# A change to a kernel

A Trainium2 kernel in raw Bass. Each change is traced through the code before it is run; then its result is given, and at the end why.

## The inputs

From the reference program:

~~~python
kernel_name = 'mk_vit_tower_d1_tok_img768_r4_f0a727'
~~~

The reference program's inputs, by name, type and shape:

~~~text
x: float32 [64, 3, 224, 224]
L0_tok_W_lin: float32 [192, 768]
L0_tok_b_lin: float32 [192]
L0_tok_cls_token: float32 [1, 192]
L0_attn_qkv_weight: float32 [576, 192]
L0_attn_proj_weight: float32 [192, 192]
L0_ffn_gate_weight: float32 [8, 192]
L0_ffn_gate_bias: float32 [8]
L0_ffn_w1: float32 [8, 128, 192]
L0_ffn_w2: float32 [8, 192, 128]
L0_ffn_w3: float32 [8, 128, 192]
L0_ffn_sw1: float32 [128, 192]
L0_ffn_sw2: float32 [192, 128]
L0_ffn_sw3: float32 [128, 192]
~~~

## The kernel

This version passes the check below. Parts that the changes do not touch are left out, as marked.

~~~python
from contextlib import ExitStack
import concourse.bass as bass
from concourse import mybir
F32 = mybir.dt.float32
F16 = mybir.dt.float16
ACT = mybir.ActivationFunctionType
ALU = mybir.AluOpType
AX = mybir.AxisListType
IMAGES = 64
CHANNELS, SIDE, GRID = 3, 224, 14
PS = SIDE // GRID
PATCHES = GRID * GRID
TOKENS = PATCHES + 1
PCHUNKS = CHANNELS * PS * PS // 128
TR = 99
SLOTS = 2 * TR
KEYS = (TR - 1, TR)
C = 192
# ... lines 19 to 30 stand in the diff
TOTAL = IMAGES * TOKENS
LANES = 4
GT = 128 * LANES
FULL = TOTAL // GT
REST = (TOTAL - FULL * GT) // LANES
# ... lines 36 to 45 stand in the diff
    eng.sem_inc(settled, 1)
class Index:
    def __init__(self, i, c, unroll=UNROLL, limit=IMAGES):
        self.i, self.c, self.unroll, self.limit = i, c, unroll, limit
    def back(self, d):
        return Index(self.i, self.c - d, self.unroll, self.limit)
    @property
    def known(self):
        return isinstance(self.i, int)
    def active(self):
        return not self.known or 0 <= self.unroll * self.i + self.c < self.limit
    def times(self, per, plus=0):
# ... lines 58 to 63 stand in the diff
              ident, before4, before8, out):
    hidden_dram = nc.dram_tensor("hidden_dram", [IMAGES, TOKENS, C], F32).ap()
    with ExitStack() as ctx:
        def sb(name, shape, dt=F32):
            return ctx.enter_context(nc.sbuf_tensor(name, shape, dt))
        def sem(name):
            return ctx.enter_context(nc.semaphore(name))
        with ExitStack():
            def stage(name, shape):
# ... lines 73 to 86 stand in the diff
            bef8 = sb("bef8", [128, EXPERTS, EXPERTS])
            eps = sb("eps", [128, 1])
            minus_half = sb("minus_half", [128, LANES])
            eps_qk = sb("eps_qk", [128, 1])
            lin_f = stage("lin_f", [128, PCHUNKS, C])
            qkv_f = stage("qkv_f", [KC, 2, 3 * C])
            proj_f = stage("proj_f", [KC, 2, C])
            gate_f = stage("gate_f", [KC, 2, EXPERTS])
# ... lines 95 to 108 stand in the diff
            h_lnvar = sb("h_lnvar", [TR, 2])
            xnorm = sb("xnorm", [TR, 2, C])
            xT_hi = sb("xT_hi", [KC, 2, SLOTS], F16)
            xT_lo = sb("xT_lo", [KC, 2, SLOTS], F16)
            qk_sq = sb("qk_sq", [TR, 2 * HEADS, D])
# ... lines 114 to 126 stand in the diff
            onT_lo = sb("onT_lo", [KC, 2, SLOTS], F16)
            h2 = [sb(f"h2{p}", [TR, 2, C]) for p in range(2)]
            w_loaded = [sem(f"w_loaded{n}") for n in range(len(weights))]
            consts_loaded = sem("consts_loaded")
            w_centred = sem("w_centred")
            w_hi_done = sem("w_hi_done")
            w_lo_done = sem("w_lo_done")
            consts_set = sem("consts_set")
            v_zeroed = sem("v_zeroed")
            with nc.Block() as block:
                @block.sync
                def _(sp):
                    for n, (f, _, _, dram) in enumerate(weights):
                        sp.dma_start(f[:], dram).then_inc(w_loaded[n], 16)
                    for tile, dram in others:
                        sp.dma_start(tile[:], dram).then_inc(consts_loaded, 16)
                    sp.wait_ge(consts_loaded, 16 * len(others))
                @block.scalar
# ... lines 145 to 158 stand in the diff
                    dve.wait_ge(w_centred, 2)
                    dve.tensor_scalar(qk_mean[:], qk_mean[:], 1.0 / D, None, ALU.mult).then_inc(w_lo_done, 1)
                    dve.wait_ge(w_lo_done, 1)
                    for k in range(2):
                        qk = qkv_f[:, k, 0:2 * C].rearrange("p (h d) -> p h d", d=D)
                        mean = qk_mean[:, k, :].unsqueeze(2).broadcast_to([KC, 2 * HEADS, D])
                        last = dve.tensor_tensor(qk, qk, mean, ALU.subtract)
                    last.then_inc(w_centred, 1)
                    for n, (f, hi, lo, _) in enumerate(weights):
                        dve.wait_ge(w_hi_done, n + 1)
                        dve.scalar_tensor_tensor(out=lo[:], in0=f[:], scalar=SW, in1=hi[:],
                                                 op0=ALU.mult, op1=ALU.subtract).then_inc(w_lo_done, 1)
                @block.gpsimd
                def _(pool):
                    pool.memset(eps[:], EPS)
# ... lines 174 to 237 stand in the diff
                for c in range(UNROLL):
                    step(Index(i, c))
            for k in range(IMAGES, IMAGES + 5):
                step(Index(0, k))
        block = ctx.enter_context(nc.Block())
# ... lines 243 to 254 stand in the diff
                image = hidden_dram[n.times(1)]
                sp.dma_start(image[1:TOKENS].rearrange("(t p) c -> p t c", t=2),
                             h2[p][0:TR - 1, :, :]).then_inc(h2_out[p], 16)
                sp.dma_start(image[0:1], h2[p][TR - 1:TR, 1, :]).then_inc(h2_out[p], 16)
            def step(k):
                if k.active():
                    load(k)
                if k.back(5).active():
                    store(k.back(5))
# ... lines 264 to 267 left out
        def _(pe):
            def products(outs, lhs, rhs, chunks):
                (lhs_hi, lhs_lo), (rhs_hi, rhs_lo) = lhs, rhs
                for k in range(chunks):
                    pe.matmul(outs, lhs_hi(k), rhs_hi(k), start=(k == 0), stop=False)
# ... lines 273 to 289 stand in the diff
                    for k in range(2):
                        last = pe.transpose(feat[:, k, t * TR:(t + 1) * TR], src[:, t, k * KC:(k + 1) * KC],
                                            id32[0:TR, 0:TR])
                last.then_inc(done, 1)
            def from_xT(outs, t, cols):
# ... lines 295 to 297 left out
            def qk(n, t):
                if t == 0:
                    pe.wait_ge(xThi_done, n.times(1, 1))
                    pe.wait_ge(xTlo_done, n.times(1, 1))
                if reached(n.times(2, t)):
                    pe.wait_ge(qknorm_done, n.times(2, t))
                from_xT(ps_qk[0:TR, 0:2 * C], t, slice(0, 2 * C)).then_inc(qk_done, 1)
            def values(n, embedded):
                if embedded.active():
                    pe.wait_ge(h_done, embedded.times(1, 1))
                for t in range(2):
                    last = from_xT(hid[:, t, :], t, slice(2 * C, 3 * C))
# ... lines 310 to 355 stand in the diff
                pe.wait_ge(onTlo_done, n.times(1, 1))
                for t in range(2):
                    s = slice(t * TR, (t + 1) * TR)
                    last = products(tok[:, t, :], (lambda k: onT_hi[:, k, s], lambda k: onT_lo[:, k, s]),
                                    (lambda k: proj_hi[:, k, :], lambda k: proj_lo[:, k, :]), 2)
# ... lines 361 to 415 stand in the diff
                    act.wait_ge(v_done, n.times(1))
                act.activation(xT_hi[:], x_feat, ACT.Copy, scale=SX).then_inc(xThi_done, 1)
            def square(n, t):
                act.wait_ge(qk_done, n.times(2, t + 1))
                if reached(n.times(2, t)):
                    act.wait_ge(qkvar_done, n.times(2, t))
                act.activation(qk_sq[:], qk_ps, ACT.Square, scale=1.0 / SS).then_inc(sq_done, 1)
            def h_rstds(n):
                act.wait_ge(mv_done, n.times(2, 2))
                act.activation(h_lnvar[:], meanvar[:, :, 1], ACT.Ln, bias=eps[0:TR]).then_inc(hln_done, 1)
                act.wait_ge(hln_done, n.times(1, 1))
                act.activation(h_rstd[:], h_lnvar[:], ACT.Exp, scale=-0.5).then_inc(hrstd_done, 1)
            def qk_rstds(n, t):
                act.wait_ge(qkvar_done, n.times(2, t + 1))
                act.activation(qk_lnvar[:], qk_var[:], ACT.Ln, bias=eps_qk[0:TR],
                               scale=(SS / SQ) ** 2 / D).then_inc(qkln_done, 1)
                act.wait_ge(qkln_done, n.times(2, t + 1))
                act.activation(qk_rstd[:], qk_lnvar[:], ACT.Exp, scale=-0.5).then_inc(qkrstd_done, 1)
# ... lines 434 to 457 stand in the diff
                if reached(n.times(1)):
                    act.wait_ge(proj_done, n.times(1))
# ... lines 460 to 510 stand in the diff
                dve.wait_ge(stats_done, n.times(2, 2))
                settle(dve, settled)
                for t in range(2):
                    dve.bn_aggr(meanvar[:, t, :], stats[:, t, :]).then_inc(mv_done, 1)
            def norm_hidden(n):
                dve.wait_ge(hrstd_done, n.times(1, 1))
# ... lines 517 to 523 stand in the diff
                dve.wait_ge(xThi_done, n.times(1, 1))
                dve.scalar_tensor_tensor(out=xT_lo[:], in0=x_feat, scalar=SX, in1=xT_hi[:],
                                         op0=ALU.mult, op1=ALU.subtract).then_inc(xTlo_done, 1)
            def qk_variance(n, t):
                dve.wait_ge(sq_done, n.times(2, t + 1))
# ... lines 529 to 557 stand in the diff
                if reached(n.times(QUADS, -QUADS)):
                    dve.wait_ge(av_done, n.times(QUADS, -QUADS))
                own = v[p][:].rearrange("p t h e -> p (t h) e")[:, :, 0:D]
                dve.tensor_scalar(own, ps_hid[0:TR, 0:2 * C].rearrange("p (h d) -> p h d", d=D), 1.0 / SS, None,
                                  ALU.mult).then_inc(v_set, 1)
            def o_out(n, t):
# ... lines 564 to 571 left out
            def onT_out(n):
                dve.wait_ge(onThi_done, n.times(1, 1))
                dve.scalar_tensor_tensor(out=onT_lo[:], in0=o_feat, scalar=SX, in1=onT_hi[:],
                                         op0=ALU.mult, op1=ALU.subtract).then_inc(onTlo_done, 1)
            def residual(n):
                p = n.mod(2)
# ... lines 578 to 635 stand in the diff
    with ExitStack() as ctx:
        def ps(name, shape, dt=F32):
            return ctx.enter_context(nc.psum_tensor(name, shape, dt))
        T, E, G = LANES, EXPERTS, EGROUPS
        hin = [sb(f"hin{p}", [128, T, C]) for p in range(2)]
# ... lines 641 to 686 left out
        GROUPS_B = FULL + 1
# ... lines 688 to 691 left out
        def part(dram, g):
# ... lines 693 to 695 left out
        def run(fori, body):
# ... lines 697 to 705 left out
        block = ctx.enter_context(nc.Block())
        @block.sync
        def _(sp):
# ... lines 709 to 727 left out
        def _(pe):
            def transposes(g):
                R = rows_of(g)
# ... lines 731 to 733 left out
                for k in range(2):
                    for t in range(T):
                        last = pe.transpose(ps_x[k][0:KC, t * R:(t + 1) * R], bnorm[0:R, t, k * KC:(k + 1) * KC],
                                            id32[0:R, 0:R])
                last.then_inc(yT_done, 1)
            def gate(g):
# ... lines 740 to 742 left out
                for t in range(T):
                    s = slice(t * R, (t + 1) * R)
                    dst = ps_x[0][0:R, t * E:(t + 1) * E]
                    for k in range(2):
                        pe.matmul(dst, yT_hi[p][:, k, s], gate_hi[:, k, :], start=(k == 0), stop=False)
                        pe.matmul(dst, yT_hi[p][:, k, s], gate_lo[:, k, :], start=False, stop=False)
                        last = pe.matmul(dst, yT_lo[p][:, k, s], gate_hi[:, k, :], start=False, stop=(k == 1))
                last.then_inc(gate_done, 1)
            def inner_products(g, e):
# ... lines 752 to 757 left out
                for w, bank in ((0, ps_h1[b]), (1, ps_h3[b])):
                    for k in range(2):
# ... lines 760 to 762 left out
                        last = pe.matmul(bank[:, 0:N], w13_lo[:, k, e, w, :], yT_hi[p][:, k, 0:N],
# ... lines 764 to 799 left out
        def _(act):
# ... lines 801 to 806 left out
            def gate_out(g):
                R = rows_of(g)
# ... lines 809 to 986 left out
        def _(pool):
            settled = sem("pool_settled_b")
            def rstds(g):
                R = rows_of(g)
# ... lines 991 to 1008 left out
    xp = np.zeros((IMAGES, 128, PCHUNKS, SLOTS), np.float32)
# ... lines 1010 to 1014 left out
    bias_cls = np.empty((TR, 2, C), np.float32)
# ... lines 1016 to 1021 left out
    gate_bias = np.empty((128, LANES, EXPERTS), np.float32)
# ... lines 1023 to 1038 left out
~~~

## The check

Each version is built for the chip and then run in the instruction-level simulator with its race detector on. The run must end, and the outputs must be finite and agree with the reference within bounds. A version can fail by a data race, a semaphore race, a deadlock, NaN or inf, wrong values, a read of memory that it has not written, or a refusal by the build. The simulator fills memory that was never written with NaN and refuses most reads of bytes that still belong to an earlier tile. The race detector takes semaphore waits and drains, with what follows from them, as order. Queue order serves between TensorE's matmuls and transposes, except in the row-tile case below; on another engine it does not order a compute instruction's write after an earlier compute instruction's read, whatever the distance. It also counts as data races, when nothing orders them, two engines on one PSUM bank and 32-partition quadrant, reads included; two matmuls from different row tiles of one tiling mode into one bank and quadrant; and two Pool instructions in which different Q7 cores both read or both write the same 16 partitions, the cores being counted from each operand's start partition. A wait on an engine's compute instruction covers its earlier compute instructions. Most reads of SBUF or PSUM bytes last written under another tensor's name are refused, padding included.

## Change 1, to the kernel above

~~~diff
--- before.py
+++ after.py
@@ -19,12 +19,10 @@
 KC = C // 2
 HEADS, D = 12, 16
 PAIRS = HEADS // 2
-GROUPS = 2 * PAIRS
-QB = 64
 QUAD = 4
 QUADS = HEADS // QUAD
+QB = 32
 VB = 32
-RING = 8
 EXPERTS, INTER = 8, 128
 NE = EXPERTS + 1
 EGROUPS = 4
@@ -36,10 +34,12 @@
 SX = 64.0
 SW = 256.0
 SS = SX * SW
+SV = 16.0
 SQ = 16.0
 SA = 64.0
 EPS = 1e-5
-UNROLL = 4
+UNROLL = 8
+HB = 8
 def reached(value):
     return not isinstance(value, int) or value > 0
 def settle(eng, settled):
@@ -58,6 +58,8 @@
         return self.i * (self.unroll * per) + (self.c * per + plus)
     def halves(self, per, plus=0):
         return self.i * (self.unroll // 2 * per) + (self.c // 2 * per + plus)
+    def quarters(self, per, plus=0):
+        return self.i * (self.unroll // 4 * per) + (self.c // 4 * per + plus)
     def mod(self, m):
         return self.c % m
 def vit_layer(nc, xp, w_lin, bias_cls, w_qkv, w_proj, w_gate, gate_bias, w13, w2,
@@ -73,14 +75,12 @@
                 return sb(name, shape)
             def split_pair(name, shape):
                 return sb(name + "_hi", shape, F16), sb(name + "_lo", shape, F16)
-            lin_hi, lin_lo = split_pair("lin", [128, PCHUNKS, C])
             qkv_hi, qkv_lo = split_pair("qkv", [KC, 2, 3 * C])
             proj_hi, proj_lo = split_pair("proj", [KC, 2, C])
             gate_hi, gate_lo = split_pair("gate", [KC, 2, EXPERTS])
             w13_hi, w13_lo = split_pair("w13", [KC, 2, NE, 2, INTER])
             w2_hi, w2_lo = split_pair("w2", [INTER, NE, C])
             id32 = sb("id32", [128, 128])
-            id16 = sb("id16", [128, 128], F16)
             biascls = sb("biascls", [TR, 2, C])
             gbias = sb("gbias", [128, LANES, EXPERTS])
             bef4 = sb("bef4", [128, EGROUPS, EGROUPS])
@@ -95,14 +95,12 @@
             w13_f = stage("w13_f", [KC, 2, NE, 2, INTER])
             w2_f = stage("w2_f", [INTER, NE, C])
             qk_mean = stage("qk_mean", [KC, 2, 2 * HEADS])
-            weights = [(lin_f, lin_hi, lin_lo, w_lin), (qkv_f, qkv_hi, qkv_lo, w_qkv),
+            weights = [(qkv_f, qkv_hi, qkv_lo, w_qkv),
                        (proj_f, proj_hi, proj_lo, w_proj), (gate_f, gate_hi, gate_lo, w_gate),
                        (w13_f, w13_hi, w13_lo, w13), (w2_f, w2_hi, w2_lo, w2)]
-            others = [(id32, ident), (biascls, bias_cls), (gbias, gate_bias), (bef4, before4), (bef8, before8)]
-            xin = [sb(f"xin{p}", [128, PCHUNKS, SLOTS]) for p in range(2)]
-            x_hi = [sb(f"x_hi{p}", [128, PCHUNKS, SLOTS], F16) for p in range(2)]
-            x_lo = [sb(f"x_lo{p}", [128, PCHUNKS, SLOTS], F16) for p in range(2)]
-            h = [sb(f"h{p}", [TR, 2, C]) for p in range(4)]
+            others = [(lin_f, w_lin), (id32, ident), (biascls, bias_cls), (gbias, gate_bias), (bef4, before4), (bef8, before8)]
+            xin = [sb(f"xin{p}", [128, PCHUNKS, SLOTS]) for p in range(4)]
+            h = [sb(f"h{p}", [TR, 2, C]) for p in range(HB)]
             stats = sb("stats", [TR, 2, 6])
             meanvar = sb("meanvar", [TR, 2, 2])
             h_rstd = sb("h_rstd", [TR, 2])
@@ -114,13 +112,12 @@
             qk_var = sb("qk_var", [TR, 2 * HEADS])
             qk_lnvar = sb("qk_lnvar", [TR, 2 * HEADS])
             qk_rstd = sb("qk_rstd", [TR, 2 * HEADS])
-            qk_norm = [sb(f"qk_norm{t}", [TR, 2 * HEADS, D]) for t in range(2)]
-            qk_split = [sb(f"qk_split{t}", [TR, 2 * HEADS, QB], F16) for t in range(2)]
-            qT = [sb(f"qT{p}", [128, PAIRS, SLOTS], F16) for p in range(2)]
-            kT = [[sb(f"kT{p}{hh}", [128, PAIRS, SLOTS], F16) for hh in range(2)] for p in range(2)]
+            qk_norm = [sb(f"qk_norm{t}", [TR, 2 * HEADS, QB]) for t in range(2)]
+            qT = [sb(f"qT{p}", [128, QUADS, SLOTS]) for p in range(2)]
+            kT = [sb(f"kT{p}", [128, QUADS, SLOTS]) for p in range(2)]
             v = [sb(f"v{p}", [TR, 2, HEADS, VB]) for p in range(2)]
-            prob = [sb(f"prob{r}", [TR, 2, SLOTS]) for r in range(RING)]
-            oT = sb("oT", [128, QUADS, SLOTS])
+            prob = [sb(f"prob{q}", [TR, QUAD, 2, SLOTS]) for q in range(QUADS)]
+            oT = [sb(f"oT{p}", [128, QUADS, SLOTS]) for p in range(2)]
             o_rden = sb("o_rden", [TR, 2, HEADS])
             o_norm = sb("o_norm", [TR, 2, C])
             onT_hi = sb("onT_hi", [KC, 2, SLOTS], F16)
@@ -145,14 +142,12 @@
                 def _(act):
                     for n, (f, hi, _, _) in enumerate(weights):
                         act.wait_ge(w_loaded[n], 16)
-                        if n == 1:
+                        if n == 0:
                             act.wait_ge(w_centred, 3)
                         act.activation(hi[:], f[:], ACT.Copy, scale=SW).then_inc(w_hi_done, 1)
-                    act.wait_ge(consts_loaded, 16 * len(others))
-                    act.activation(id16[:], id32[:], ACT.Copy).then_inc(consts_set, 1)
                 @block.vector
                 def _(dve):
-                    dve.wait_ge(w_loaded[1], 16)
+                    dve.wait_ge(w_loaded[0], 16)
                     for k in range(2):
                         qk = qkv_f[:, k, 0:2 * C].rearrange("p (h d) -> p h d", d=D)
                         dve.tensor_reduce(qk_mean[:, k, :], qk, AX.X, ALU.add).then_inc(w_centred, 1)
@@ -174,64 +169,57 @@
                     pool.memset(minus_half[:], -0.5)
                     pool.memset(eps_qk[:], (SS / SQ) ** 2 * EPS)
                     for t in range(2):
-                        pool.memset(qk_split[t][:], 0.0)
+                        pool.memset(qk_norm[t][:], 0.0)
                     for p in range(2):
-                        for hh in range(2):
-                            pool.memset(kT[p][hh][:], 0.0)
                         pool.memset(v[p][:], 0.0).then_inc(v_zeroed, 1)
                     pool.wait_ge(v_zeroed, 2)
                     for p in range(2):
                         last = pool.memset(v[p][:].rearrange("p t h e -> p (t h) e")[:, :, D:D + 1], 1.0)
                     last.then_inc(consts_set, 1)
-                    pool.wait_ge(consts_set, 2)
+                    pool.wait_ge(consts_set, 1)
         phase_a(nc, xp, hidden_dram, sem, locals())
         phase_b(nc, hidden_dram, out, sem, sb, locals())
 def phase_a(nc, xp, hidden_dram, sem, bufs):
-    (lin_hi, lin_lo, qkv_hi, qkv_lo, proj_hi, proj_lo, id32, id16, biascls, eps, eps_qk, xin, x_hi, x_lo,
+    (lin_f, qkv_hi, qkv_lo, proj_hi, proj_lo, id32, biascls, eps, eps_qk, xin,
      h, stats, meanvar, h_rstd, h_lnvar, xnorm, xT_hi, xT_lo, qk_sq, qk_var, qk_lnvar, qk_rstd,
-     qk_norm, qk_split, qT, kT, v, prob, oT, o_rden, o_norm, onT_hi, onT_lo, h2) = (
+     qk_norm, qT, kT, v, prob, oT, o_rden, o_norm, onT_hi, onT_lo, h2) = (
         bufs[n] for n in (
-            "lin_hi lin_lo qkv_hi qkv_lo proj_hi proj_lo id32 id16 biascls eps eps_qk xin x_hi x_lo "
+            "lin_f qkv_hi qkv_lo proj_hi proj_lo id32 biascls eps eps_qk xin "
             "h stats meanvar h_rstd h_lnvar xnorm xT_hi xT_lo qk_sq qk_var qk_lnvar qk_rstd "
-            "qk_norm qk_split qT kT v prob oT o_rden o_norm onT_hi onT_lo h2").split())
+            "qk_norm qT kT v prob oT o_rden o_norm onT_hi onT_lo h2").split())
     with ExitStack() as ctx:
         def ps(name, shape, dt=F32):
             return ctx.enter_context(nc.psum_tensor(name, shape, dt))
         ps_hid = ps("ps_hid", [128, 512])
-        ps_tr = ps("ps_tr", [128, 512])
         ps_qk = ps("ps_qk", [128, 512])
-        ps_qkT = ps("ps_qkT", [128, 1024], F16)
-        ps_sc = [ps(f"ps_sc{b}", [128, 512]) for b in range(2)]
-        ps_o = [ps(f"ps_o{t}", [128, 512]) for t in range(2)]
+        ps_mix = ps("ps_mix", [128, 512])
+        ps_o = ps("ps_o", [128, 512])
+        ps_sc = ps("ps_sc", [128, QUAD, 512])
         hid = ps_hid[0:TR, 0:2 * C].rearrange("p (t c) -> p t c", t=2)
-        tok = ps_tr[0:TR, 0:2 * C].rearrange("p (t c) -> p t c", t=2)
-        o_feat = ps_tr[0:KC, 0:2 * SLOTS].rearrange("p (k s) -> p k s", k=2)
         x_feat = ps_qk[0:KC, 0:2 * SLOTS].rearrange("p (k s) -> p k s", k=2)
         qk_ps = ps_qk[0:TR, 0:2 * C].rearrange("p (h d) -> p h d", d=D)
-        TRP = TR + 1
-        qkT_ps = ps_qkT[:, 0:PAIRS * TRP].rearrange("p (b s) -> p b s", s=TRP)
-        sc = [b[:, 0:2 * SLOTS].rearrange("p (h s) -> p h s", h=2) for b in ps_sc]
-        o_quad = [ps_o[q // 2][:, (q % 2) * SLOTS:(q % 2 + 1) * SLOTS] for q in range(QUADS)]
-        o_tok = ps_tr[0:TR, 0:QUADS * 128].rearrange("p (h e) -> p h e", e=VB)
-        x_in = [sem(f"x_in{p}") for p in range(2)]
+        qkT_ps = ps_mix[:, 0:QUADS * TR].rearrange("p (b s) -> p b s", s=TR)
+        o_feat = ps_mix[0:KC, 0:2 * SLOTS].rearrange("p (k s) -> p k s", k=2)
+        o_tok = ps_mix[0:TR, 0:QUADS * 128].rearrange("p (h e) -> p h e", e=VB)
+        tok = ps_mix[0:TR, 0:2 * C].rearrange("p (t c) -> p t c", t=2)
+        sc = ps_sc[0:TR, :, 0:2 * SLOTS].rearrange("p h (m s) -> p h m s", m=2)
+        o_quad = ps_o[:, 0:SLOTS]
+        x_in = [sem(f"x_in{p}") for p in range(4)]
         h2_out = [sem(f"h2_out{p}") for p in range(2)]
         hid_done, xT_done, qk_done, v_done = sem("hid_done"), sem("xT_done"), sem("qk_done"), sem("v_done")
         qkT_done, sc_done, av_done = sem("qkT_done"), sem("sc_done"), sem("av_done")
         otok_done, onT_done, proj_done = sem("otok_done"), sem("onT_done"), sem("proj_done")
-        xhi_done, xThi_done, sq_done, exp_done = sem("xhi_done"), sem("xThi_done"), sem("sq_done"), sem("exp_done")
+        xThi_done, sq_done, exp_done = sem("xThi_done"), sem("sq_done"), sem("exp_done")
         qkT_out, v_set, oT_out, onThi_done = sem("qkT_out"), sem("v_set"), sem("oT_out"), sem("onThi_done")
-        xlo_done, h_done, stats_done, mv_done = sem("xlo_done"), sem("h_done"), sem("stats_done"), sem("mv_done")
+        h_done, stats_done, mv_done = sem("h_done"), sem("stats_done"), sem("mv_done")
         xnorm_done, xTlo_done, qkvar_done, qknorm_done = (
             sem("xnorm_done"), sem("xTlo_done"), sem("qkvar_done"), sem("qknorm_done"))
         rden_done, onorm_done, onTlo_done, h2_done = (
             sem("rden_done"), sem("onorm_done"), sem("onTlo_done"), sem("h2_done"))
-        hln_done, hrstd_done, qkln_done, qkrstd_done, qkhi_done = (
-            sem("hln_done"), sem("hrstd_done"), sem("qkln_done"), sem("qkrstd_done"), sem("qkhi_done"))
-        qksplit_done = sem("qksplit_done")
-        def ring(n, j):
-            return (n.mod(2) * GROUPS + j) % RING
+        hln_done, hrstd_done, qkln_done, qkrstd_done = (
+            sem("hln_done"), sem("hrstd_done"), sem("qkln_done"), sem("qkrstd_done"))
         def run(fori, step):
-            first = 2
+            first = 1
             for k in range(first * UNROLL):
                 step(Index(0, k))
             with fori(first, IMAGES // UNROLL) as i:
@@ -243,12 +231,10 @@
         @block.sync
         def _(sp):
             def load(n):
-                p = n.mod(2)
-                if reached(n.times(1, -1)):
-                    sp.wait_ge(xhi_done, n.times(1, -1))
-                if reached(n.times(1, -1)):
-                    sp.wait_ge(xlo_done, n.times(1, -1))
-                sp.dma_start(xin[p][:], xp[n.times(1)]).then_inc(x_in[p], 16)
+                q = n.mod(4)
+                if reached(n.times(1, -3)):
+                    sp.wait_ge(hid_done, n.times(1, -3))
+                sp.dma_start(xin[q][:], xp[n.times(1)]).then_inc(x_in[q], 16)
             def store(n):
                 p = n.mod(2)
                 sp.wait_ge(h2_done, n.times(1, 1))
@@ -273,17 +259,19 @@
                     pe.matmul(outs, lhs_hi(k), rhs_lo(k), start=False, stop=False)
                     last = pe.matmul(outs, lhs_lo(k), rhs_hi(k), start=False, stop=(k == chunks - 1))
                 return last
-            def embed(n, t):
-                p, s = n.mod(2), slice(t * TR, (t + 1) * TR)
-                if t == 0:
-                    pe.wait_ge(xhi_done, n.times(1, 1))
-                    pe.wait_ge(xlo_done, n.times(1, 1))
+            def embed(n, part):
+                q = n.mod(4)
+                if part == 0:
+                    pe.wait_ge(x_in[q], n.quarters(16, 16))
+                    if reached(n.times(1)):
+                        pe.wait_ge(h_done, n.times(1))
                     if reached(n.times(1, -1)):
                         pe.wait_ge(v_set, n.times(1, -1))
-                last = products(hid[:, t, :],
-                                (lambda k: x_hi[p][:, k, s], lambda k: x_lo[p][:, k, s]),
-                                (lambda k: lin_hi[:, k, :], lambda k: lin_lo[:, k, :]), PCHUNKS)
-                if t == 1:
+                for j in range(4 * part, 4 * part + 4):
+                    t, k = j // PCHUNKS, j % PCHUNKS
+                    last = pe.matmul(hid[:, t, :], xin[q][:, k, t * TR:(t + 1) * TR], lin_f[:, k, :],
+                                     start=(k == 0), stop=(k == PCHUNKS - 1))
+                if part == 2:
                     last.then_inc(hid_done, 1)
             def transpose_tokens(feat, src, done):
                 for t in range(2):
@@ -310,46 +298,50 @@
                 last.then_inc(v_done, 1)
             def transpose_qk(n, t, w):
                 if w == 0:
-                    pe.wait_ge(qksplit_done, n.times(2, t + 1))
+                    pe.wait_ge(qknorm_done, n.times(2, t + 1))
                 if reached(n.times(4, 2 * t + w)):
                     pe.wait_ge(qkT_out, n.times(4, 2 * t + w))
-                part = qk_split[t][:, w * HEADS:(w + 1) * HEADS, :].rearrange("p (b h) e -> p b (h e)", h=2)
-                for b in range(PAIRS):
-                    last = pe.transpose(qkT_ps[:, b, 0:TR], part[:, b, :], id16[0:TR, 0:TR])
+                part = qk_norm[t][:, w * HEADS:(w + 1) * HEADS, :].rearrange("p (b h) e -> p b (h e)", h=QUAD)
+                for b in range(QUADS):
+                    last = pe.transpose(qkT_ps[:, b, :], part[:, b, :], id32[0:TR, 0:TR])
                 last.then_inc(qkT_done, 1)
-            def scores(n, j):
-                p, pair, m = n.mod(2), j // 2, j % 2
-                if j == 0:
+            def scores(n, quad):
+                p = n.mod(2)
+                if quad == 0:
                     pe.wait_ge(qkT_out, n.times(4, 4))
-                if reached(n.times(GROUPS, j - 1)):
-                    pe.wait_ge(exp_done, n.times(GROUPS, j - 1))
-                for hh in range(2):
-                    last = pe.matmul(sc[j % 2][0:KEYS[m], hh, :], kT[p][hh][:, pair, m * TR:m * TR + KEYS[m]],
-                                     qT[p][:, pair, :], start=True, stop=True)
+                if reached(n.times(PAIRS, 2 * quad)):
+                    pe.wait_ge(exp_done, n.times(PAIRS, 2 * quad))
+                for m in range(2):
+                    for place in range(QUAD):
+                        rows = slice(QB * place, QB * place + QB)
+                        last = pe.matmul(sc[:, place, m, :], kT[p][rows, quad, m * TR:(m + 1) * TR],
+                                         qT[p][rows, quad, :], start=True, stop=True)
                 last.then_inc(sc_done, 1)
             def attend(n, quad):
                 p = n.mod(2)
                 if quad == 0:
                     pe.wait_ge(v_set, n.times(1, 1))
-                if quad % 2 == 0:
-                    if reached(n.times(2, quad // 2 - 1)):
-                        pe.wait_ge(oT_out, n.times(2, quad // 2 - 1))
-                pe.wait_ge(exp_done, n.times(GROUPS, 4 * quad + 4))
+                if reached(n.times(QUADS, quad)):
+                    pe.wait_ge(oT_out, n.times(QUADS, quad))
+                pe.wait_ge(exp_done, n.times(PAIRS, 2 * quad + 2))
                 for m in range(2):
                     rows = slice(0, KEYS[m])
                     for place in range(QUAD):
-                        head = QUAD * quad + place
-                        weights = prob[ring(n, 2 * (head // 2) + m)]
-                        last = pe.matmul(o_quad[quad][VB * place:VB * place + VB, :], v[p][rows, m, head, :],
-                                         weights[rows, head % 2, :], start=(m == 0), stop=(m == 1))
+                        last = pe.matmul(o_quad[VB * place:VB * place + VB, :], v[p][rows, m, QUAD * quad + place, :],
+                                         prob[quad][rows, place, m, :], start=(m == 0), stop=(m == 1))
                 last.then_inc(av_done, 1)
-            def o_by_token(n, t):
+            def o_by_token(n, t, before, transposed):
                 if t == 0:
-                    pe.wait_ge(oT_out, n.times(2, 2))
+                    pe.wait_ge(oT_out, n.times(QUADS, QUADS))
+                    if before.active():
+                        pe.wait_ge(h2_done, before.times(1, 1))
                 else:
                     pe.wait_ge(onorm_done, n.times(2, 1))
+                    if transposed.active():
+                        pe.wait_ge(qkT_out, transposed.times(4, 1))
                 for q in range(QUADS):
-                    last = pe.transpose(ps_tr[0:TR, q * 128:(q + 1) * 128], oT[:, q, t * TR:(t + 1) * TR], id32[:])
+                    last = pe.transpose(ps_mix[0:TR, q * 128:(q + 1) * 128], oT[n.mod(2)][:, q, t * TR:(t + 1) * TR],
+                                        id32[:])
                 last.then_inc(otok_done, 1)
             def project(n):
                 pe.wait_ge(onThi_done, n.times(1, 1))
@@ -361,55 +353,57 @@
                 last.then_inc(proj_done, 1)
             def step(k):
                 n1, n2, n3, n4, n5 = (k.back(d) for d in (1, 2, 3, 4, 5))
-                for slot in range(PAIRS):
-                    if slot == 2 and n1.active():
-                        embed(n1, 1)
-                    if slot % 2 == 1:
-                        attended = (n3 if slot == 5 else n4)
-                        if attended.active():
-                            attend(attended, (slot // 2 + 1) % QUADS)
-                    scored, pair = (n3 if slot > 1 else n4), (slot - 2) % PAIRS
-                    if scored.active():
-                        scores(scored, 2 * pair)
-                        scores(scored, 2 * pair + 1)
-                    if slot < 2 and n3.active():
-                        transpose_qk(n3, 1, slot)
-                    if slot > 3 and n2.active():
-                        transpose_qk(n2, 0, slot - 4)
-                    if slot == 0 and n2.active():
-                        pe.wait_ge(xnorm_done, n2.times(1, 1))
-                        if reached(n2.times(2)):
-                            pe.wait_ge(qknorm_done, n2.times(2))
-                        transpose_tokens(x_feat, xnorm, xT_done)
-                    if slot == 0 and n1.active():
-                        embed(n1, 0)
-                    if slot == 1 and n5.active():
+                if n4.active():
+                    scores(n4, 2)
+                    attend(n4, 1)
+                if n3.active():
+                    if n5.active():
                         pe.wait_ge(onorm_done, n5.times(2, 2))
-                        transpose_tokens(o_feat, o_norm, onT_done)
-                    if slot == 1 and n2.active():
-                        qk(n2, 0)
-                    if slot == 2 and n5.active():
-                        project(n5)
-                    if slot == 3 and n2.active():
-                        qk(n2, 1)
-                    if slot == 4 and n2.active():
-                        values(n2, n1)
-                    if slot == 4 and n4.active():
-                        if n5.active():
-                            pe.wait_ge(h2_done, n5.times(1, 1))
-                        o_by_token(n4, 0)
-                    if slot == 5 and n4.active():
-                        o_by_token(n4, 1)
+                    transpose_qk(n3, 0, 1)
+                if n2.active():
+                    pe.wait_ge(xnorm_done, n2.times(1, 1))
+                    if reached(n2.times(2)):
+                        pe.wait_ge(qknorm_done, n2.times(2))
+                    transpose_tokens(x_feat, xnorm, xT_done)
+                if n1.active():
+                    embed(n1, 1)
+                if n3.active():
+                    transpose_qk(n3, 1, 0)
+                if n2.active():
+                    qk(n2, 0)
+                if n3.active():
+                    transpose_qk(n3, 1, 1)
+                if n1.active():
+                    embed(n1, 2)
+                if n3.active():
+                    scores(n3, 0)
+                if n5.active():
+                    pe.wait_ge(onorm_done, n5.times(2, 2))
+                    transpose_tokens(o_feat, o_norm, onT_done)
+                if n4.active():
+                    attend(n4, 2)
+                if n2.active():
+                    qk(n2, 1)
+                if n5.active():
+                    project(n5)
+                if n3.active():
+                    scores(n3, 1)
+                    attend(n3, 0)
+                if n4.active():
+                    o_by_token(n4, 0, n5, n2)
+                if n2.active():
+                    values(n2, n1)
+                    if n4.active():
+                        pe.wait_ge(onorm_done, n4.times(2, 1))
+                    transpose_qk(n2, 0, 0)
+                if k.active():
+                    embed(k, 0)
+                if n4.active():
+                    o_by_token(n4, 1, n5, n2)
             run(pe.Fori, step)
         @block.scalar
         def _(act):
             act.preload_act_table_set("natural_log_exp_and_others")
-            def split_x(n):
-                p = n.mod(2)
-                act.wait_ge(x_in[p], n.halves(16, 16))
-                if reached(n.times(1, -1)):
-                    act.wait_ge(hid_done, n.times(1, -1))
-                act.activation(x_hi[p][:], xin[p][:], ACT.Copy, scale=SX).then_inc(xhi_done, 1)
             def xT_out(n):
                 act.wait_ge(xT_done, n.times(1, 1))
                 if reached(n.times(1)):
@@ -434,24 +428,23 @@
             def qT_copy(n, t):
                 act.wait_ge(qkT_done, n.times(4, 2 * t + 1))
                 if t == 0:
-                    if reached(n.times(GROUPS, -GROUPS)):
-                        act.wait_ge(sc_done, n.times(GROUPS, -GROUPS))
-                cols = slice(t * TR, (t + 1) * TR)
-                act.activation(qT[n.mod(2)][:, :, cols], qkT_ps[:, :, 0:TR], ACT.Copy).then_inc(qkT_out, 1)
-            def oT_copy(n, b):
-                act.wait_ge(av_done, n.times(QUADS, b + 2))
-                if reached(n.times(2)):
-                    act.wait_ge(otok_done, n.times(2))
-                quads = slice(0, 2) if b == 0 else slice(2, 3)
-                cols = 2 * SLOTS if b == 0 else SLOTS
-                act.activation(oT[:, quads, :].rearrange("p q s -> p (q s)"), ps_o[b][:, 0:cols],
-                               ACT.Copy).then_inc(oT_out, 1)
-            def exponent(n, j):
-                rows = slice(0, KEYS[j % 2])
-                act.wait_ge(sc_done, n.times(GROUPS, j + 1))
-                if reached(n.times(QUADS, j // 4 - 1)):
-                    act.wait_ge(av_done, n.times(QUADS, j // 4 - 1))
-                act.activation(prob[ring(n, j)][rows], sc[j % 2][rows], ACT.Exp,
+                    if reached(n.times(QUADS, -QUADS)):
+                        act.wait_ge(sc_done, n.times(QUADS, -QUADS))
+                act.activation(qT[n.mod(2)][:, :, t * TR:(t + 1) * TR], qkT_ps, ACT.Copy).then_inc(qkT_out, 1)
+            def oT_copy(n, quad):
+                act.wait_ge(av_done, n.times(QUADS, quad + 1))
+                if quad == 0:
+                    if reached(n.times(2, -2)):
+                        act.wait_ge(otok_done, n.times(2, -2))
+                act.activation(oT[n.mod(2)][:, quad, :], o_quad, ACT.Copy).then_inc(oT_out, 1)
+            def exponent(n, quad, two):
+                act.wait_ge(sc_done, n.times(QUADS, quad + 1))
+                if two == 0:
+                    if reached(n.times(QUADS, quad + 1 - QUADS)):
+                        act.wait_ge(av_done, n.times(QUADS, quad + 1 - QUADS))
+                places = slice(2 * two, 2 * two + 2)
+                act.activation(prob[quad][:, places].rearrange("p h m s -> p h (m s)"),
+                               ps_sc[0:TR, places, 0:2 * SLOTS], ACT.Exp,
                                scale=D ** -0.5 / (SQ * SQ)).then_inc(exp_done, 1)
             def onT_out(n):
                 act.wait_ge(onT_done, n.times(1, 1))
@@ -460,51 +453,46 @@
                 act.activation(onT_hi[:], o_feat, ACT.Copy, scale=SX).then_inc(onThi_done, 1)
             def step(k):
                 n1, n2, n3, n4, n5 = (k.back(d) for d in (1, 2, 3, 4, 5))
-                for slot in range(PAIRS):
-                    if slot == 2 and n4.active():
-                        oT_copy(n4, 0)
-                    if slot == 4 and n4.active():
-                        oT_copy(n4, 1)
-                    if slot == 2 and k.active():
-                        split_x(k)
-                    if slot == 2 and n2.active():
-                        qk_rstds(n2, 0)
-                    scored, pair = (n3 if slot > 1 else n4), (slot - 2) % PAIRS
-                    if scored.active():
-                        exponent(scored, 2 * pair)
-                        exponent(scored, 2 * pair + 1)
-                    if slot == 0 and n3.active():
-                        qT_copy(n3, 1)
-                    if slot == 0 and n2.active():
-                        xT_out(n2)
-                    if slot == 1 and n5.active():
-                        onT_out(n5)
-                    if slot == 1 and n2.active():
-                        square(n2, 0)
-                    if slot == 3 and n2.active():
-                        square(n2, 1)
-                    if slot == 4 and n2.active():
-                        qk_rstds(n2, 1)
-                    if slot == 4 and n1.active():
-                        h_rstds(n1)
-                    if slot == 4 and n2.active():
-                        qT_copy(n2, 0)
+                if n4.active():
+                    exponent(n4, 2, 0)
+                    oT_copy(n4, 1)
+                    exponent(n4, 2, 1)
+                if n2.active():
+                    xT_out(n2)
+                if n3.active():
+                    qT_copy(n3, 1)
+                if n2.active():
+                    square(n2, 0)
+                    qk_rstds(n2, 0)
+                if n3.active():
+                    exponent(n3, 0, 0)
+                if n5.active():
+                    onT_out(n5)
+                if n3.active():
+                    exponent(n3, 0, 1)
+                if n4.active():
+                    oT_copy(n4, 2)
+                if n1.active():
+                    h_rstds(n1)
+                if n2.active():
+                    square(n2, 1)
+                    qk_rstds(n2, 1)
+                if n3.active():
+                    exponent(n3, 1, 0)
+                    oT_copy(n3, 0)
+                    exponent(n3, 1, 1)
+                if n2.active():
+                    qT_copy(n2, 0)
             run(act.Fori, step)
         @block.vector
         def _(dve):
             settled = sem("dve_settled_a")
-            def split_x(n):
-                p = n.mod(2)
-                dve.wait_ge(xhi_done, n.times(1, 1))
-                dve.scalar_tensor_tensor(out=x_lo[p][:], in0=xin[p][:], scalar=SX, in1=x_hi[p][:],
-                                         op0=ALU.mult, op1=ALU.subtract).then_inc(xlo_done, 1)
             def hidden(n):
-                q = n.mod(4)
+                q = n.mod(HB)
                 dve.wait_ge(hid_done, n.times(1, 1))
-                if reached(n.times(1, -3)):
-                    dve.wait_ge(h2_done, n.times(1, -3))
-                dve.scalar_tensor_tensor(out=h[q][:], in0=hid, scalar=1.0 / SS, in1=biascls[:],
-                                         op0=ALU.mult, op1=ALU.add).then_inc(h_done, 1)
+                if reached(n.times(1, 1 - HB)):
+                    dve.wait_ge(h2_done, n.times(1, 1 - HB))
+                dve.tensor_tensor(h[q][:], hid, biascls[:], ALU.add).then_inc(h_done, 1)
                 dve.wait_ge(h_done, n.times(1, 1))
                 for t in range(2):
                     dve.bn_stats(stats[:, t, :], h[q][:, t, :]).then_inc(stats_done, 1)
@@ -517,7 +505,7 @@
                 if reached(n.times(1)):
                     dve.wait_ge(xT_done, n.times(1))
                 for t in range(2):
-                    last = dve.tensor_scalar(xnorm[:, t, :], h[n.mod(4)][:, t, :], meanvar[:, t, 0:1],
+                    last = dve.tensor_scalar(xnorm[:, t, :], h[n.mod(HB)][:, t, :], meanvar[:, t, 0:1],
                                              h_rstd[:, t:t + 1], ALU.subtract, ALU.mult)
                 last.then_inc(xnorm_done, 1)
             def xT_out(n):
@@ -529,29 +517,17 @@
                 dve.tensor_reduce(qk_var[:], qk_sq[:], AX.X, ALU.add).then_inc(qkvar_done, 1)
             def qk_normalise(n, t):
                 dve.wait_ge(qkrstd_done, n.times(2, t + 1))
-                if reached(n.times(2, t - 1)):
-                    dve.wait_ge(qksplit_done, n.times(2, t - 1))
-                dve.tensor_tensor(qk_norm[t][:], qk_ps, qk_rstd[:].unsqueeze(2).broadcast_to([TR, 2 * HEADS, D]),
-                                  ALU.mult).then_inc(qknorm_done, 1)
-            def qk_first(n, t):
-                dve.wait_ge(qknorm_done, n.times(2, t + 1))
                 if reached(n.times(4, 2 * t - 2)):
                     dve.wait_ge(qkT_done, n.times(4, 2 * t - 2))
-                f, s = qk_norm[t], qk_split[t]
-                q, k = slice(0, HEADS), slice(HEADS, 2 * HEADS)
-                dve.tensor_copy(s[:, :, 0:D], f[:])
-                dve.tensor_copy(s[:, q, D:2 * D], f[:, q, :])
-                dve.tensor_copy(s[:, k, 2 * D:3 * D], f[:, k, :]).then_inc(qkhi_done, 1)
+                dve.tensor_tensor(qk_norm[t][:, :, 0:D], qk_ps,
+                                  qk_rstd[:].unsqueeze(2).broadcast_to([TR, 2 * HEADS, D]),
+                                  ALU.mult).then_inc(qknorm_done, 1)
             def kT_copy(n, t):
                 dve.wait_ge(qkT_done, n.times(4, 2 * t + 2))
                 if t == 0:
-                    if reached(n.times(GROUPS, -GROUPS)):
-                        dve.wait_ge(sc_done, n.times(GROUPS, -GROUPS))
-                cols = slice(t * TR, (t + 1) * TR)
-                for hh in range(2):
-                    rows = slice(QB * hh, QB * hh + QB)
-                    last = dve.tensor_copy(kT[n.mod(2)][hh][rows, :, cols], qkT_ps[rows, :, 0:TR])
-                last.then_inc(qkT_out, 1)
+                    if reached(n.times(QUADS, -QUADS)):
+                        dve.wait_ge(sc_done, n.times(QUADS, -QUADS))
+                dve.tensor_copy(kT[n.mod(2)][:, :, t * TR:(t + 1) * TR], qkT_ps).then_inc(qkT_out, 1)
             def v_copy(n):
                 p = n.mod(2)
                 dve.wait_ge(v_done, n.times(1, 1))
@@ -578,58 +554,38 @@
                 dve.wait_ge(proj_done, n.times(1, 1))
                 if reached(n.halves(32)):
                     dve.wait_ge(h2_out[p], n.halves(32))
-                dve.scalar_tensor_tensor(out=h2[p][:], in0=tok, scalar=1.0 / SS, in1=h[n.mod(4)][:],
+                dve.scalar_tensor_tensor(out=h2[p][:], in0=tok, scalar=1.0 / SS, in1=h[n.mod(HB)][:],
                                          op0=ALU.mult, op1=ALU.add).then_inc(h2_done, 1)
             def step(k):
                 n1, n2, n3, n4, n5 = (k.back(d) for d in (1, 2, 3, 4, 5))
-                for slot in range(PAIRS):
-                    if slot == 1 and n2.active():
-                        xT_out(n2)
-                    if slot == 2 and n2.active():
-                        qk_variance(n2, 0)
-                    if slot == 2 and n5.active():
-                        onT_out(n5)
-                    if slot == 3 and n2.active():
-                        qk_normalise(n2, 0)
-                        qk_first(n2, 0)
-                    if slot == 4 and n2.active():
-                        qk_variance(n2, 1)
-                    if slot == 5 and n2.active():
-                        kT_copy(n2, 0)
-                        qk_normalise(n2, 1)
-                        qk_first(n2, 1)
-                    if slot == 5 and n2.active():
-                        v_copy(n2)
-                    if slot == 5 and n4.active():
-                        o_out(n4, 0)
-                    if slot == 0 and n5.active():
-                        o_out(n5, 1)
-                    if slot == 1 and n3.active():
-                        kT_copy(n3, 1)
-                    if slot == 3 and n5.active():
-                        residual(n5)
-                    if slot == 3 and n1.active():
-                        hidden(n1)
-                    if slot == 4 and k.active():
-                        split_x(k)
-                    if slot == 5 and n1.active():
-                        norm_hidden(n1)
+                if n5.active():
+                    o_out(n5, 1)
+                if n3.active():
+                    kT_copy(n3, 0)
+                if n2.active():
+                    xT_out(n2)
+                if n2.active():
+                    qk_variance(n2, 0)
+                if n3.active():
+                    kT_copy(n3, 1)
+                if n2.active():
+                    qk_normalise(n2, 0)
+                if n1.active():
+                    hidden(n1)
+                if n5.active():
+                    onT_out(n5)
+                if n1.active():
+                    norm_hidden(n1)
+                if n2.active():
+                    qk_variance(n2, 1)
+                    qk_normalise(n2, 1)
+                if n5.active():
+                    residual(n5)
+                if n4.active():
+                    o_out(n4, 0)
+                if n2.active():
+                    v_copy(n2)
             run(dve.Fori, step)
-        @block.gpsimd
-        def _(pool):
-            def qk_rest(n, t):
-                pool.wait_ge(qkhi_done, n.times(2, t + 1))
-                f, s = qk_norm[t], qk_split[t]
-                q, k = slice(0, HEADS), slice(HEADS, 2 * HEADS)
-                pool.tensor_tensor(s[:, q, 2 * D:3 * D], f[:, q, :], s[:, q, 0:D], ALU.subtract)
-                pool.tensor_tensor(s[:, k, D:2 * D], f[:, k, :], s[:, k, 0:D],
-                                   ALU.subtract).then_inc(qksplit_done, 1)
-            def step(k):
-                n2 = k.back(2)
-                if n2.active():
-                    qk_rest(n2, 0)
-                    qk_rest(n2, 1)
-            run(pool.Fori, step)
 def phase_b(nc, hidden_dram, out, sem, sb, bufs):
     w13_hi, w13_lo, w2_hi, w2_lo, gate_hi, gate_lo, id32, gbias, bef4, bef8, minus_half = (
         bufs[n] for n in "w13_hi w13_lo w2_hi w2_lo gate_hi gate_lo id32 gbias bef4 bef8 minus_half".split())
~~~

### Trace

1. Hunks in order.
- Constants: GROUPS, RING go; QB 64→32; UNROLL 4→8; HB=8; `quarters` added. SV is unused.
- Setup: split lin and id16 go; lin_f moves to `others`; weights number five.
- Buffers: four xin, eight h, qk_norm padded to 32, fp32 qT/kT [128,3,198], prob[quad], two oT.
- PSUM: ps_hid, ps_qk, ps_mix, ps_o, four-bank ps_sc.
- Sync and PE: loads wait hid_done; embed in three parts; qk transposes, scores, attend and o_by_token rewritten; new step order.
- ACT and DVE: x splits go, copies and exponents change, new order. The phase A Pool block goes.

2. Space. PSUM: 1+1+1+1+4 = 8 banks, exactly full. In SBUF the changed items were lin pair 4608, lin_f 4608, xin 9504, x splits 9504, h 6144, qk_norm 3072, qk_split 6144, qT 4752, kT 9504, prob 12672, oT 2376, id16 256: 73144 B. Now 4608+19008+12288+6144+4752+4752+19008+4752 = 75312 B. Growth is 2168 B; phase B's total is left out, so it cannot be formed.

3. Setup. Does lin_f arrive before use? `sp.wait_ge(consts_loaded, 16 * len(others))` counts six loads. The qkv weight is index 0, and both `w_loaded[0]` and `if n == 0` follow it. Pool zeroes qk_norm, then the v tiles; `v_zeroed` 2 covers all of them, and consts_set reaches 1 from Pool alone, matching its wait. Bytes 16..31 of each qk_norm head stay zero under their own name.

4. Index arithmetic. n=8i+c: `quarters(16,16)` gives 32i+16(c//4)+16. For i=1, c=-1 (n=7) that is 32, which is 16·(7//4+1). `first=1` with UNROLL 8 peels images 0..7, then i=1..7, then k=64..68. The smallest dynamic wait is `n.times(1, 1 - HB)` at n=7: 0, not negative. Phase B's own `run` is left out, so its use of UNROLL cannot be judged.

5. xin. Load n waits hid_done n-3, so image n-4's last embed matmul is done, and that matmul had waited for x_in[q]; two loads on one semaphore never overlap. At k=68, nothing loads.

6. ps_hid. Part 0 does t=0,k=0..3; part 1 t=0,k=4,5 and t=1,k=0,1; part 2 t=1,k=2..5. The start at t=1 clears bits for the bank after t=0 is complete, so no sum is lost. Between parts 0 and 1 nothing else writes the bank: `values(n2, n1)` precedes `embed(k, 0)` and follows part 2. Part 0 waits h_done k and v_set k-1, hence hidden(k-1) and v_copy(k-2). Tail k=65: values(63) has no embed(64) before it; does v_copy(62) precede? PE first waits onorm_done for o_out(60,1), which DVE issues after v_copy(62). Covered.

7. Scores. Row tile `place` writes `sc[:, place, m, :]`, bank `place`; 396·4 = 1584 B fit. Different row tiles never share a bank, the case the Trainium skill's PSUM page warns of, and m=0, m=1 are the same row tile. Each is one start/stop matmul, so the bit clear harms nothing. Quad q waits exp_done 6n+2q: both exponent halves of the previous quad. All 99 rows are written, and exponent reads 99. The padded key 98 of m=0 gives finite values and is skipped by `rows = slice(0, KEYS[m])`.

8. Attend. Four column quadrants of ps_o, each with m=0 start, m=1 accumulate; clears are per bank × quadrant, so no group hits another. It waits oT_out 3n+quad, exp_done 6n+2quad+2. prob[quad] is rewritten after av_done 3n+quad-2, which is the same quad of image n-1. oT parity: otok_done 2n-2 is image n-2 complete. qT and kT wait sc_done 3n-3, also image n-2.

9. ps_mix is the crowded bank. PE order at step k:
- qk(n3,0,1): qkT_out 4n3+1 plus onorm n5 (2,2).
- qk(n3,1,0): 4n3+2. qk(n3,1,1): 4n3+3.
- o_feat(n5): is DVE's last kT copy done? `scores(n3, 0)` before it waits 4n3+4. If n3 is inactive (k=67 and k=68), onorm still covers the last user.
- project: both onThi and onTlo.
- o_by_token(n4,0): h2_done n5+1; at k=4, n5 is inactive and scores(1,0) closed the earlier copies.
- qk(n2,0,0): onorm n4 (2,1). o_by_token(n4,1): qkT_out 4n2+1, the ACT read.
No two engines overlap here. The interior of `o_out` is left out; its onorm increment is taken as following its read.

10. qkT_out is raised by ACT and DVE. Can they swap? ACT gives 4n+1, PE then issues w=1, DVE gives 4n+2, and so on; every increment waits for the former through PE. Not a semaphore race.

11. ps_qk. x_feat waits qknorm_done 2n2; qk(n2,0) waits xThi and xTlo; qk(n2,1) waits 2n2+1. ACT's square precedes DVE's normalise by way of qkvar and qkrstd. qk_norm[t] rewrite waits qkT_done 4n+2t-2: t=0 gives 4(n-1)+2, both transposes of that half. qk_var is rewritten after sq_done, which ACT issues after the former Ln.

12. Deadlock, middle step k=20. PE: scores(16,2), attend(16,1), qk(17,0,1), x transpose(18). DVE o_out(15,1), kT(17,0), xT(18). ACT exponents(16,2), xT(18), qT(17,1), square(18,0). PE then qk(18,0), transpose(17,1,1); DVE variance, kT(17,1), normalise; scores(17,0) released. ACT rstds, exponent(17,0,0), onT(15), exponent(17,0,1), oT(16,2). attend(17,0) needs oT_out 51, given by oT(16,2). DVE residual(15) follows normalise(18,1), whose ACT producers follow h_rstds(19), fed by hidden(19). Then o_by_token(16,0), o_out(16,0), values(18), v_copy(18), embed(20,0), and qT(18,0) frees o_by_token(16,1). No cycle appears.

13. h ring: hidden(n) waits h2_done n-7, so residual(n-8) and its earlier norm read are finished. stats and meanvar are rewritten after the h_done wait, which covers earlier DVE work.

14. Legality and values. Transposes are fp32 in and out; K=32 operands start at 0/32/64/96; `ps_sc[0:TR, places, ...]` reads two banks in one ACT instruction, which the Trainium skill's errata page allows. DVE's `hid + biascls` has one PSUM input. Raw x times raw lin_f needs no 1/SS, and the scale is indeed dropped. fp32 scores replace the fp16 split, so precision does not fall.

15. No fault was found. The riskiest access is o_feat's overwrite of ps_mix after kT_copy(n3,1), closed by `pe.wait_ge(qkT_out, n.times(4, 4))` in scores(n3,0). What remains is unseen phase B use of UNROLL and space. The forecast is a pass.

Verdict before the run: it passes the check (chance of passing: 86 in 100).

### Result

The version passed the check. It also gave the right result on a Trainium2 chip.

## Why change 1 passed

A near version failed with a data race:

~~~text
PsumBankConflict: PSUM bank conflict (core 0): DVE READ(ps_hid) and the earlier PE WRITE(ps_hid) both use PSUM bank 0, partitions 0-31, and nothing orders them: the earlier instruction is PE instruction #13 and engine DVE is only synchronized with PE instructions through #12.
Prior Instruction I-351 :  PE Matmult wait:S[x_in1]>=16 out=[dt.float32@ps_hid_set:[[512, 99], [1, 192]]] in=[dt.float32@lin_f_set:[[1152, 128], [1, 192]], dt.float32@xin1_set:[[1188, 128], [1, 99]]] start_tensor_calc=True stop_tensor_calc=False tile_size=(128, 128) tile_position=(0, 0) 
[cut]
~~~

From that version to this one:

~~~diff
--- before.py
+++ after.py
@@ -264,4 +264,6 @@
                 if part == 0:
                     pe.wait_ge(x_in[q], n.quarters(16, 16))
+                    if reached(n.times(1)):
+                        pe.wait_ge(h_done, n.times(1))
                     if reached(n.times(1, -1)):
                         pe.wait_ge(v_set, n.times(1, -1))
~~~

The closest place is the reuse of `ps_hid` by `embed(k, 0)`. For k ≥ 2, the earlier `values(n2, n1)` already waits `pe.wait_ge(h_done, embedded.times(1, 1))`, so `hidden(k-1)` has finished reading.

At k=1 image -1 is inactive, `values` is skipped, and the `v_set` wait is skipped because `n.times(1, -1)` is 0. Only `pe.wait_ge(h_done, n.times(1))`, with value 1, then orders `embed(1, 0)` after the read in `hidden(0)`.

The near version lacks exactly that line and its guard. Image 0 issues 4 matmuls in each of three parts, 12 in all. The message's PE #13 is thus the first matmul of image 1: it reads `xin1` and waits only `S[x_in1]>=16`. DVE is synchronized through #12, the one that raises `hid_done` to 1, so the reader is likely `dve.tensor_tensor(h[q][:], hid, biascls[:], ALU.add)` of image 0.

The deciding rule, from the check and the message, is that two engines on one PSUM bank and quadrant must be ordered. The PSUM page of the Trainium skill calls such an overlap a hardware error. `v_set` with value k-1 orders the other reader, `v_copy(k-2)`.

The trace in hindsight. Step 6 decided it: "Part 0 waits h_done k and v_set k-1" names the wait that the near version lacks. It did not single out image 1, where no other wait stands in for it, and step 15 ranked `ps_mix` as riskier.

Step 3 is false in "Bytes 16..31 of each qk_norm head stay zero": fp32 elements 16 to 31 are bytes 64 to 127, and bytes 16 to 31 hold data.

The byte totals 73144, 75312 and 2168 recount correctly. Steps 2 and 4 left space and phase B's `run` open; the pass settles both for this version. Step 9 assumed the increment inside the left-out `o_out`; the run raised no fault there.

To carry over. When a matmul into a reused PSUM bank moves ahead into the previous step, check its wait on the bank's last reader for the first images too, where a skipped inactive stage takes its wait with it.
